# A change to a kernel

A Trainium2 kernel in raw Bass. Each change is traced through the code before it is run; then its result is given, and at the end why.

## The inputs

From the reference program:

~~~python
kernel_name = 'mk_adaln_d1_jaxref_r4_b06c38'
~~~

The reference program's inputs, by name, type and shape:

~~~text
L0_attn_x: float32 [1, 2048, 512]
L0_attn_w_qkv: float32 [512, 1536]
L0_attn_b_qkv: float32 [1536]
L0_attn_w_out: float32 [512, 512]
L0_attn_b_out: float32 [512]
L0_ffn_gate_up_packed: int32 [2816, 64]
L0_ffn_gate_up_scales: float16 [4, 2816]
L0_ffn_down_packed: int32 [512, 176]
L0_ffn_down_scales: float16 [11, 512]
L0_c: float32 [1, 512]
L0_wmod: float32 [512, 3072]
~~~

## The kernel

This version passes the check below. Parts that the changes do not touch are left out, as marked.

~~~python
from contextlib import ExitStack
import concourse.bass as bass
from concourse import mybir
P = 128
S, D, H = 2048, 512, 16
HD = D // H
KT = D // P
C = 512
TC = C // P
NC = S // C
ST = S // P
HG = P // HD
NG = H // HG
NI = 1408
IT = NI // P
GU = 2 * NI
WG = 16
NIB = 8
DN = IT * D // NG
PC = GU + DN
# ... lines 21 to 27 left out
F16, BF16, I32 = mybir.dt.float16, mybir.dt.bfloat16, mybir.dt.int32
# ... lines 29 to 31 left out
def phase_a(nc, io, keep):
    QK = 2 * KT
    QS = 4
    with ExitStack() as ctx:
        def sb(name, shape, dt=F32):
            return ctx.enter_context(nc.sbuf_tensor(name, shape, dt))
        def sem(name):
            return ctx.enter_context(nc.semaphore(name))
# ... lines 40 to 56 left out
        h_hi = sb("h_hi_a", [P, 2, KT, C], F32R)
        h_lo = sb("h_lo_a", [P, 2, KT, C], F32R)
# ... lines 59 to 102 left out
        def _(sp):
            for started in (*qk_out, *v_out):
                sp.sem_inc(started, 1)
            def load_x(i):
                sp.dma_start(xs[:, :, :], io["x"][bass.ds(i * C, C), :]
                             .rearrange("(t p) d -> p t d", p=P)).then_inc(x_loaded, 16)
            for t in range(TC):
                sp.dma_start(xs[:, t, :], io["x"][t * P:(t + 1) * P, :]).then_inc(x0_loaded[t], 16)
# ... lines 111 to 152 left out
        def _(act):
            act.sem_inc(qk_evac, 2)
            act.sem_inc(ht_done, 1)
            act.dma_start(c_row[:, :], io["c"].partition_broadcast(P)).then_inc(small_loaded, 16)
            act.dma_start(bias_qk[:, :], io["bias_qk"]).then_inc(small_loaded, 16)
            act.dma_start(bias_v[:, :], io["bias_v"].partition_broadcast(P)).then_inc(small_loaded, 16)
# ... lines 159 to 188 left out
            def chunk(i, more):
                for n in range(QK):
# ... lines 191 to 197 left out
                    nc.scalar.activation(qf[:, n % 2, :], qk_ps[n % 2][:, :], ACT.Identity,
                                         bias=bias_qk[:, n:n + 1],
                                         scale=HD ** -0.5 if n < KT else 1.0).then_inc(qk_evac, 1)
# ... lines 201 to 209 left out
        def _(dve):
            dve.sem_inc(v_evac, 2)
            dve.sem_inc(h_lo_done, 1)
            dve.sem_inc(qk_lo_done, 1)
            def statistics(i, t):
# ... lines 215 to 220 left out
                dve.sem_inc(stats_seen, 1)
                nc.vector.bn_aggr(mv[:, t, :], stats[:, t, :]).then_inc(mv_done, 1)
            def normalize(i):
                dve.wait_ge(sd_done, i + 1)
                nc.vector.reciprocal(rstd[:, 1, :], rstd[:, 0, :]).then_inc(rstd_done, 1)
                dve.wait_ge(rstd_done, i + 1)
                dve.wait_ge(tp_done, i * KT + 1)
                for t in range(TC):
                    nc.vector.tensor_scalar(xn[:, t, :], xs[:, t, :], mv[:, t, 0:1], rstd[:, 1, t:t + 1],
                                            ALU.subtract, ALU.mult).then_inc(xn_done, 1)
            def split_h(i, tiles=range(KT)):
# ... lines 232 to 234 left out
                for f in tiles:
                    dve.wait_ge(ht_done, i * KT + f + 2)
                    nc.vector.tensor_copy(h_hi[:, i % 2, f, :], ht[:, f, :]).then_inc(h_hi_done, 1)
# ... lines 238 to 245 left out
            def modulation(n):
                m = MOD_ORDER[n]
                dve.wait_ge(mod_loaded[n % 2], 16 * (n // 2) + 16)
                for f in range(KT):
# ... lines 250 to 252 left out
                    last = nc.vector.scalar_tensor_tensor(
                        out=mod_junk[:, :], in0=mod_w[:, n % 2, f, :], scalar=1.0, in1=c_row[:, :],
                        op0=ALU.mult, op1=ALU.mult, accum_out=mods[:, m, f:f + 1]).then_inc(clamp_step, 1)
# ... lines 256 to 273 left out
                else:
                    nc.vector.tensor_scalar(mods[:, m, :], mods[:, m, :], 1.0, None, ALU.mult).then_inc(mod_done, 1)
# ... lines 276 to 318 left out
        def _(pe):
            pe.sem_inc(tp_done, 1)
            pe.sem_inc(qk_ready, 1)
            pe.sem_inc(v_ready, 1)
# ... lines 323 to 330 left out
            def project(i, kind, n):
# ... lines 332 to 337 left out
                for f in range(KT):
                    if (kind, n) == UNITS[0]:
                        pe.wait_ge(h_lo_done, i * KT + f + 2)
                    if kind == "qk":
                        cols = slice(n * P, (n + 1) * P)
                        parts = [(w_hi[:, f, cols], h_hi[:, i % 2, f, :]), (w_lo[:, f, cols], h_hi[:, i % 2, f, :]),
                                 (w_hi[:, f, cols], h_lo[:, i % 2, f, :])]
                        out = qk_ps[n % 2]
                    else:
                        rows = slice(n * P, (n + 1) * P)
                        wv = slice(2 * D, 3 * D)
                        parts = [(h_hi[:, i % 2, f, rows], w_hi[:, f, wv]), (h_hi[:, i % 2, f, rows], w_lo[:, f, wv]),
# ... lines 350 to 364 left out
def attention_and_feed_forward(nc, io, keep):
    BR, XR, PR = 3, 3, 3
    STRIPS = [slice(n * HD, (n + 1) * HD) for n in range(P // HD)]
    ROWM = 3 * HD
    PIECES = 6
    PW = PC // PIECES
    DOWN_PIECES = DN // PW
    STEPS = [TC * (c + 1) for c in range(NC)]
    NSTEP = sum(STEPS)
    ROUND = [(g, c, k) for g in range(NG) for c in range(NC) for k in range(STEPS[c])]
    START = {(g, c): ROUND.index((g, c, 0)) for g in range(NG) for c in range(NC)}
    LAST = NG - 1
    def units(g, c):
        return [(g, c, t, j, b) for t in range(TC) for j in range(HG) for b in range(c + 1)]
    UNIT = [x for g in range(NG) for c in range(NC) for x in units(g, c)]
    AHEAD = 44
    PLAN = [[] for _ in ROUND]
    ROWS_AT = [[] for _ in ROUND]
    for g in range(NG):
        todo = [x for x in UNIT[AHEAD:] if x[0] == g]
        first, end = (0, START[0, 3] - 3) if g == 0 else (START[g - 1, 3] - 2, START[g, 3] - 2)
        for n, x in enumerate(todo):
            at = first + n * (end - first) // len(todo)
            PLAN[at].append(x)
            if x[2:] == (TC - 1, HG - 1, x[1]):
                ROWS_AT[at + 1].append(x[:2])
                assert at + 1 < START[x[:2]]
    ROW_ORDER = [(0, 0)] + [x for at in ROWS_AT for x in at]
    assert UNIT[len(units(0, 0)) - 1] == units(0, 0)[-1]
    PIECE_ORDER = [(2 * u + s, p) for u in range(NG // 2)
# ... lines 395 to 397 left out
    PIECES_AT = [[] for _ in ROUND]
    for n in range(NPIECE // 2):
        PIECES_AT[START[0, 3] + 5 * n if n < 8 else START[1, 3] + 4 * (n - 8)].append(n)
        PIECES_AT[START[2, 0] + 2 + 7 * n // 2].append(NPIECE // 2 + n)
# ... lines 402 to 412 stand in the diff
        return (t + 1) * P if b == c else C
    LAG = 2
# ... lines 415 to 427 left out
    with ExitStack() as ctx:
        def sb(name, offset, shape, dt=F32):
            return nc.alloc_sbuf_tensor_at(name, shape, dt, offset=HOME + offset)
        def sem(name):
            return ctx.enter_context(nc.semaphore(name))
        q_st = [sb("q_st0", 0, [P, HG, S], F16), sb("q_st1", 69632, [P, HG, S], F16)]
        k_st = [sb("k_st0", 187008, [P, HG, S], F16), sb("k_st1", 86016, [P, HG, S], F16)]
        v_g = [sb("v_g0", 16384, [P, ST, P]), sb("v_g1", 102400, [P, ST, P])]
        w_gu_all = sb("w_gu", 24576, [P, KT * GU], F16)
        w_dn_all = sb("w_dn", 47104, [P, IT * D], F32R)
        prob = sb("prob", 110592, [P, PR, HG, C])
# ... lines 439 to 449 stand in the diff
        row_max = sb("row_max", 209792, [P, TC * HG])
        max16 = sb("max16", 209856, [P, TC * HG], F16)
        ones = sb("ones", 209888, [P, HD])
        shift = sb("shift", 210016, [P, 1], I32)
        full_scale = sb("full_scale", 210048, [P, 1], F16)
        sc16 = sb("sc16", 210080, [P, GU // P * KT], F16)
        sc = sb("sc", 210272, [P, GU // P * KT])
        eps = sb("eps_c", 210624, [P, 2])
        stats = sb("stats_c", 210656, [P, TC, 6])
        mv = sb("mv_c", 210752, [P, TC, 2])
# ... lines 460 to 465 stand in the diff
        xy = sb("xy", 16384, [P, KT, C])
# ... lines 467 to 474 stand in the diff
        h1 = sb("h1", 108544, [P, 2, C])
        h1_hi = sb("h1_hi", 112640, [P, HB, C], F32R)
# ... lines 477 to 482 left out
        def banks(*names):
            with ExitStack() as stack:
                return [stack.enter_context(nc.psum_tensor(name, [P, C], F32)) for name in names]
# ... lines 486 to 492 left out
        q_loaded = [sem(f"q_loaded{s}") for s in range(2)]
        k_loaded = [sem(f"k_loaded{s}") for s in range(2)]
        v_loaded = [sem(f"v_loaded{s}") for s in range(2)]
        packed_loaded = [sem(f"packed_loaded{n}") for n in range(2)]
        shift_loaded = sem("shift_loaded")
        wo_loaded = sem("wo_loaded")
        wo_split = sem("wo_split")
# ... lines 500 to 510 left out
        sc_ready = sem("sc_ready")
        rows_read = sem("rows_read")
        prob_ready = sem("prob_ready")
# ... lines 514 to 526 stand in the diff
        decoded = sem("decoded")
        scales_loaded = sem("scales_loaded")
        b_loaded = sem("b_loaded")
# ... lines 530 to 541 left out
        x1_done = sem("x1_done")
# ... lines 543 to 585 left out
        def _(sp):
            sp.dma_start(shift[:, :], io["shifts"]).then_inc(shift_loaded, 16)
            for cols, loaded in ((slice(0, C), first_loaded[0]), (slice(C, 2 * C), first_loaded[1]),
                                 (slice(2 * C, S), rest_loaded)):
                for stack, tile, parts in ((k_st[0], KT, (0, 1, 0)), (q_st[0], 0, (0, 0, 1))):
                    for n, part in enumerate(parts):
                        sp.dma_start(stack[n * HD:(n + 1) * HD, :, cols],
                                     io["qk_parts"][tile, part].rearrange("(j d) s -> d j s", j=HG)[:, :, cols])\
                          .then_inc(loaded, 16)
                if loaded is first_loaded[1]:
                    for s in range(2):
                        sp.dma_start(k_st[s][ROWM:ROWM + 1, :, :], io["minus_unit"]).then_inc(units_loaded, 16)
            sp.dma_start(v_g[0][:, :, :], io["v_rows"][:, 0:P].rearrange("(t p) d -> p t d", p=P))\
              .then_inc(v_loaded[0], 16)
            sp.dma_start(io["gate_row"].rearrange("g (f p) -> p g f", p=P), keep["gates"][:, :, :],
                         allow_slow_non_contiguous=True).then_inc(gates_sent, 16)
            sp.dma_start(gab[:, :], io["b_out"].partition_broadcast(P)).then_inc(b_loaded, 16)
            sp.dma_start(sc16[:, :], io["scales"]).then_inc(scales_loaded, 16)
# ... lines 604 to 627 stand in the diff
            def load_x(i):
                sp.dma_start(x1_rows(i, 0, TC), io["x"][bass.ds(i * C, C), :]
                             .rearrange("(t p) d -> p t d", p=P)).then_inc(x_loaded, 16)
            def tail(i, last=False):
                for t in range(TC):
# ... lines 633 to 636 left out
                    sp.dma_start(io["out"][bass.ds(i * C + t * P, P), :], ht[:, t, :]).then_inc(out_sent, 16)
            def chunk(i, first, last):
                if not last:
                    sp.wait_ge(tp_done, i * KT + KT)
                    sp.wait_ge(y_loaded, i * 16 + 16)
                    sp.sem_inc(xy_free, 1)
                    load_y(i + 1)
                if not first:
                    tail(i - 1)
                if not last:
# ... lines 647 to 661 stand in the diff
            tail(NC - 1, True)
# ... lines 663 to 669 stand in the diff
            nc.gpsimd.memset(eps[:, 0:1], EPS).then_inc(consts_c, 1)
            nc.gpsimd.memset(eps[:, 1:2], RMS_EPS).then_inc(consts_c, 1)
            nc.gpsimd.memset(full_scale[:, :], 2.0 ** 14).then_inc(full_scale_set, 1)
            pool.wait_ge(full_scale_set, 1)
            def values(n):
                return code[:, n % 2, :].bitcast(F16).rearrange("p (w h) -> p w h", h=2)[:, :, 1]
            def down_count(n):
                return n // (2 * PIECES) * (2 * DOWN_PIECES) + n % (2 * PIECES)
            def unpack(n):
                g, p = PIECE_ORDER[n]
                pool.wait_ge(masked, n + 1)
                nc.gpsimd.tensor_tensor(w_gu_all[:, g * GU + p * PW:g * GU + (p + 1) * PW], values(n),
                                        full_scale[:, :].to_broadcast([P, PW]), ALU.mult).then_inc(decoded, 1)
            def unpack_down(n):
                g, p = PIECE_ORDER[n]
                at = g * DN + p * PW - GU
                d = down_count(n)
                pool.wait_ge(scale_loaded, 16 * d + 16)
                pool.wait_ge(masked, n + 1)
                nc.gpsimd.tensor_tensor(down_val[:, :], values(n), down_scale[:, :], ALU.mult).then_inc(decoded, 1)
                pool.wait_ge(decoded, n + 3)
                if d + 1 < NG * DOWN_PIECES:
                    load_scale(d + 1)
                high = w_dn_all[:, at:at + PW]
                nc.gpsimd.tensor_copy(high, down_val[:, :]).then_inc(down_hi_done, 1)
# ... lines 695 to 697 left out
                nc.gpsimd.tensor_tensor(down_lo[:, :], down_val[:, :], high.bitcast(F32),
                                        ALU.subtract).then_inc(down_lo_done, 1)
                pool.wait_ge(down_lo_done, d + 2)
                pool.dma_start(io["w_dn_lo"][:, at:at + PW], down_lo[:, :]).then_inc(down_out, 16)
            def load_scale(d):
# ... lines 703 to 720 stand in the diff
                    pool.wait_ge(gates_loaded, 16)
                nc.gpsimd.tensor_tensor(wo_stage[:, k, :], wo_stage[:, k, :], gate_rows[:, 0, :], ALU.mult)\
                  .then_inc(wo_split, 1)
                pool.wait_ge(wo_split, 3 * k + 1)
                nc.gpsimd.tensor_copy(wo_hi[:, k, :], wo_stage[:, k, :]).then_inc(wo_split, 1)
                pool.wait_ge(wo_split, 3 * k + 2)
                nc.gpsimd.tensor_tensor(wo_lo[:, k, :], wo_stage[:, k, :], wo_hi[:, k, :].bitcast(F32),
                                        ALU.subtract).then_inc(wo_split, 1)
# ... lines 729 to 734 left out
            def hidden(i, o):
                pool.wait_ge(silu_done, i * IT + o + 1)
                pool.wait_ge(d_read, i * ND + DB + d_place(o, 1, KT - 1) + 1)
                nc.gpsimd.tensor_tensor(h1[:, o % 2, :], h1[:, o % 2, :], gu[:, o % 2, 1, :], ALU.mult)\
# ... lines 739 to 742 left out
                                        ALU.subtract).then_inc(h1_lo_done, 1)
            def finish(i, tiles=range(TC)):
# ... lines 745 to 750 stand in the diff
                        hidden(i, o - 1)
                        low(i, o - 1)
                    if not first and o == 3:
                        finish(i - 1)
# ... lines 755 to 767 stand in the diff
                        load_piece(n + 2)
                    if n % (2 * PIECES) < 2 * DOWN_PIECES:
# ... lines 770 to 776 left out
            pool.wait_ge(step_done, NG * NSTEP + NSTEP + PR)
            pool.wait_ge(down_out, 16 * NG * DOWN_PIECES)
            for (a, b), loaded in zip(LO_PARTS, lo_loaded):
                pool.dma_start(w_dn_lo[:, a:b, :], io["w_dn_lo"].rearrange("p (t o) -> p t o", t=IT)[:, a:b, :])\
                  .then_inc(loaded, 16)
# ... lines 782 to 787 left out
        def _(act):
            act.sem_inc(prob_ready, 1)
            act.sem_inc(y_copied, 1)
            act.sem_inc(sums_copied, 1)
            act.sem_inc(a_read, 1)
            entry = [0]
            def rows(g, c):
                act.wait_ge(sc_ready, entry[0] + 1)
                for j in range(HG):
                    nc.scalar.copy(q_st[g % 2][ROWM:ROWM + 1, j, c * C:(c + 1) * C],
                                   sc_ps[entry[0] % BR][j * HD:j * HD + 1, :]).then_inc(rows_read, 1)
                entry[0] += 1
            def exponentials(at, g, c, k):
                for j in range(HG):
                    act.wait_ge(sc_ready, entry[0] + 1)
                    if j == 0:
                        act.wait_ge(step_done, at + NSTEP + 1)
                    nc.scalar.activation(prob[:, at % PR, j, lo(c, k):C], sc_ps[entry[0] % BR][:, lo(c, k):C],
                                         ACT.Exp).then_inc(prob_ready, 1)
                    entry[0] += 1
# ... lines 808 to 816 stand in the diff
                nc.scalar.activation(rstd[:, 0, :], mv[:, :, 1], ACT.Sqrt, bias=eps[:, 0:1]).then_inc(sd_done, 1)
            def modulate(i, f):
# ... lines 819 to 855 left out
            def chunk(i, first, last):
                if not first:
# ... lines 858 to 860 left out
                for o in range(IT + 1):
# ... lines 862 to 873 left out
                    if (o, 1) in TAIL_AT and not first:
# ... lines 875 to 877 left out
                    if (o, 1) in TP_AT and not last:
                        if TP_AT[o, 1] == 0 and not first:
# ... lines 880 to 886 left out
            for at, (g, c, k) in enumerate(ROUND):
                exponentials(at, g, c, k)
                if k == 0 and at:
                    copy_out(*ROUND[at - 1][:2])
# ... lines 891 to 895 left out
            copy_out(LAST, NC - 1)
# ... lines 897 to 910 left out
                                     scale=DOWN_SCALE ** 2 / D).then_inc(rms_done, 1)
        @block.vector
# ... lines 913 to 920 stand in the diff
            dve.wait_ge(shift_loaded, 16)
# ... lines 922 to 933 stand in the diff
                for g, c, t, j, b in todo:
                    n = unit[0]
                    dve.wait_ge(mx_ready, n + 1)
                    nc.vector.reduce_max(max_part[:, t * HG + j, b:b + 1], mx_ps[n % XR][:, 0:bank_width(c, t, b)], X)\
                      .then_inc(mx_free, 1)
                    unit[0] += 1
                    if (t, j, b) == (TC - 1, HG - 1, c):
                        dve.wait_ge(mx_free, n + 1 + MX0 + XR)
                        nc.vector.reduce_max(row_max[:, :], max_part[:, :, 0:c + 1], X).then_inc(row_max_done, 1)
                        chunks[0] += 1
# ... lines 944 to 960 stand in the diff
                dve.wait_ge(scales_loaded, 16)
                nc.vector.tensor_tensor(gab[:, :], gab[:, :], gate_rows[:, 0, :], ALU.mult).then_inc(gab_done, 1)
                nc.vector.tensor_scalar(gate_rows[:, 1, :], gate_rows[:, 1, :], DOWN_SCALE, None, ALU.mult)\
                  .then_inc(gate_scaled, 1)
                nc.vector.tensor_copy(sc[:, :], sc16[:, :]).then_inc(scaled, 1)
            def split_y(i, t):
# ... lines 967 to 969 left out
                cols = slice(t * P, (t + 1) * P)
                nc.vector.tensor_copy(y_hi[:, t % 2, :, :], xy[:, :, cols]).then_inc(y_hi_done, 1)
                dve.wait_ge(y_hi_done, i * TC + t + 1)
                nc.vector.tensor_tensor(y_lo[:, t % 2, :, :], xy[:, :, cols], y_hi[:, t % 2, :, :].bitcast(F32),
                                        ALU.subtract).then_inc(y_lo_done, 1)
            def residual(i, t):
                dve.wait_ge(prod_ready, i * TC + t + 2)
                dve.wait_ge(bias_added, i * TC + t + 1)
                nc.vector.tensor_tensor(row_tile(i, t), row_tile(i, t), front_bank(i, t)[:, :], ALU.add)\
                  .then_inc(x1_done, 1)
            def statistics(i, t):
                dve.wait_ge(x1_done, i * TC + t + 2)
                dve.sem_inc(rows_seen, 1)
                nc.vector.bn_stats(stats[:, t, :], row_tile(i, t)).then_inc(stats_done, 1)
                dve.wait_ge(stats_done, i * TC + t + 1)
                dve.sem_inc(rows_seen, 1)
                nc.vector.bn_aggr(mv[:, t, :], stats[:, t, :]).then_inc(mv_done, 1)
            def normalize(i):
                dve.wait_ge(sd_done, i + 1)
                nc.vector.reciprocal(rstd[:, 1, :], rstd[:, 0, :]).then_inc(rstd_done, 1)
                dve.wait_ge(rstd_done, i + 1)
                dve.wait_ge(y_lo_done, i * TC + TC)
                for t in range(TC):
                    nc.vector.tensor_scalar(xy[:, t, :], row_tile(i, t), mv[:, t, 0:1], rstd[:, 1, t:t + 1],
                                            ALU.subtract, ALU.mult).then_inc(xn_done, 1)
            def split_h(i):
                for f in range(KT):
                    dve.wait_ge(ht_done, i * KT + f + 1)
                    nc.vector.tensor_copy(h_hi[:, f, :], ht[:, f, :]).then_inc(h_hi_done, 1)
                    dve.wait_ge(h_hi_done, i * KT + f + 1)
                    nc.vector.tensor_tensor(h_lo[:, f, :], ht[:, f, :], h_hi[:, f, :],
                                            ALU.subtract).then_inc(h_lo_done, 1)
            def add_group(i, o, s, k):
# ... lines 1003 to 1008 left out
                nc.vector.scalar_tensor_tensor(out=gu[:, o % 2, s, :], in0=d_ps[n % DB][:, :],
                                               scalar=sc_gu[:, s * IT + o, k:k + 1], in1=gu[:, o % 2, s, :],
                                               op0=ALU.mult, op1=ALU.add).then_inc(d_read, 1)
# ... lines 1012 to 1015 left out
            def tail_norm(i, tiles):
                if 0 in tiles:
                    dve.wait_ge(rms_done, i + 1)
                    nc.vector.reciprocal(rms[:, 1, :], rms[:, 0, :]).then_inc(rms_inv, 1)
                    dve.wait_ge(rms_inv, i + 1)
                for t in tiles:
                    nc.vector.scalar_tensor_tensor(out=ht[:, t, :], in0=ht[:, t, :], scalar=rms[:, 1, t:t + 1],
                                                   in1=gate_rows[:, 1, :], op0=ALU.mult, op1=ALU.mult)\
                      .then_inc(normed, 1)
            def hidden_last(i, o):
                dve.wait_ge(silu_done, i * IT + o + 1)
                dve.wait_ge(d_read, i * ND + DB + d_place(o, 1, KT - 1) + 1)
                nc.vector.tensor_tensor(h1[:, o % 2, :], h1[:, o % 2, :], gu[:, o % 2, 1, :], ALU.mult)\
# ... lines 1029 to 1032 left out
            def rows_last(i):
                dve.wait_ge(out_sent, i * (16 * TC))
                for t in range(TC):
                    dve.wait_ge(rms_done, i + t + 1)
                    nc.vector.reciprocal(rms[:, 1, t:t + 1], rms[:, 0, t:t + 1]).then_inc(rms_inv, 1)
                    dve.wait_ge(rms_inv, i + t + 1)
                    nc.vector.scalar_tensor_tensor(out=ht[:, t, :], in0=acc_ps[t][:, :], scalar=rms[:, 1, t:t + 1],
                                                   in1=gate_rows[:, 1, :], op0=ALU.mult, op1=ALU.mult)\
# ... lines 1041 to 1044 left out
            def chunk(i, first, last):
                if not first:
                    acc_out(i - 1)
                for o in range(IT):
                    for k in range(1, KT):
                        for s in range(2):
                            add_group(i, o, s, k)
                        if not first and (o, k) == (3, 1):
                            tail_norm(i - 1, (2, 3))
                        if not last:
                            place = o * (KT - 1) + k - 1
                            for (tile, slot), t in PROD_AT.items():
# ... lines 1057 to 1061 left out
                                if after == 2 and t + 2 < TC:
                                    split_y(i + 1, t + 2)
                            if o == 3 and k < KT - 1:
# ... lines 1065 to 1072 stand in the diff
                    split_h(i + 1)
            maxima(UNIT[:AHEAD])
            for at in range(len(ROUND)):
# ... lines 1076 to 1078 left out
                if at in SPLIT_AT:
                    split_y(0, SPLIT_AT[at])
                for part in range(KT):
# ... lines 1082 to 1089 stand in the diff
                    t = FRONT_AT[at]
                    if t + 2 < TC:
                        split_y(0, t + 2)
# ... lines 1093 to 1104 left out
        def _(pe):
            pe.sem_inc(step_done, NSTEP + PR)
            pe.sem_inc(prod_ready, 1)
            unit, exps, copies = [0], [0], [0]
            readers = []
            def unit_scores(x):
# ... lines 1111 to 1116 left out
                for m, strip in enumerate(STRIPS):
                    last = nc.tensor.matmul(mx_ps[bank][strip, 0:w], q_st[s][0:ROWM, j, q0 + m * HD:q0 + (m + 1) * HD],
                                            k_st[s][0:ROWM, j, b * C:b * C + w], start=True, stop=(b < c),
                                            tile_position=(0, m * HD))
                if b == c:
                    for m, strip in enumerate(STRIPS):
                        last = nc.tensor.matmul(mx_ps[bank][strip, w - P:w], keep["identb"][:, strip],
                                                keep["mask_qk"][:, :], start=False, stop=True, tile_position=(0, m * HD))
# ... lines 1125 to 1129 left out
            def maxima(todo):
                for x in todo:
# ... lines 1132 to 1134 left out
                    if g and x[1:] == (0, 0, 0, 0):
                        pe.wait_ge(q_loaded[g % 2], 48 * ((g - 1) // 2 + 1))
                        pe.wait_ge(k_loaded[g % 2], 48 * ((g - 1) // 2 + 1))
# ... lines 1138 to 1150 left out
            def scores(g, c, k, heads):
                a, s = lo(c, k), g % 2
                for j in heads:
                    bank = sc_ps[len(readers) % BR]
                    wait_free()
                    if k == 0 and j == 0:
                        pe.wait_ge(rows_read, HG * (ROW_ORDER.index((g, c)) + 1))
# ... lines 1158 to 1170 left out
            def values_product(at):
                g, c, k = ROUND[at]
                a = lo(c, k)
                pe.wait_ge(prob_ready, HG * at + HG + 1)
                if k == c == 0:
                    pe.wait_ge(v_loaded[g % 2], g // 2 * 16 + 16)
                if k == 0:
                    pe.wait_ge(y_copied, g * NC + c + 1)
# ... lines 1179 to 1182 left out
            def sums(at):
                g, c, k = ROUND[at]
                a = lo(c, k)
                if k == 0:
                    pe.wait_ge(sums_copied, g * NC + c + 1)
# ... lines 1188 to 1191 left out
                last.then_inc(step_done, 1)
            def out_product(i, t):
                if isinstance(i, int) and i == 0:
                    if t == 0:
                        pe.wait_ge(wo_split, 3 * KT)
                        pe.wait_ge(mx_free, MX0 + XR + len(UNIT))
                    elif t == TC - 1:
                        pe.wait_ge(x1_done, 2)
                elif t:
                    pe.wait_ge(x1_done, i * TC + t + 1)
# ... lines 1202 to 1207 left out
            def transposes(i, f):
                if f == 0:
                    pe.wait_ge(x1_done, i * TC + TC + 1)
# ... lines 1211 to 1216 left out
            def group_sum(i, o, s, k):
                cols = slice((s * IT + o) * P, (s * IT + o + 1) * P)
                if o == s == 0:
                    pe.wait_ge(h_lo_done, i * KT + k + 1)
                if k:
                    n = d_place(o, s, k)
                    if isinstance(i, int) and i == 0 and n == 0:
                        pe.wait_ge(y_copied, NG * NC + 1)
                        pe.wait_ge(sums_copied, NG * NC + 1)
# ... lines 1226 to 1233 left out
            def down(i, t, r, first):
# ... lines 1235 to 1241 left out
                for (a, _), loaded in zip(LO_PARTS, lo_loaded):
                    if (t, r) == (a, 0) and first:
                        pe.wait_ge(loaded, 16)
# ... lines 1245 to 1275 left out
            for at, (g, c, k) in enumerate(ROUND):
# ... lines 1277 to 1292 left out
            values_product(len(ROUND) - 1)
            sums(len(ROUND) - 1)
# ... lines 1295 to 1297 left out
            pe.wait_ge(down_hi_done, NG * DOWN_PIECES)
# ... lines 1299 to 1302 left out
def adaln_layer(nc, io):
    with ExitStack() as ctx:
        def sb(name, shape, dt=F32):
            return ctx.enter_context(nc.sbuf_tensor(name, shape, dt))
        keep = {
            "ident": sb("ident", [P, P]), "ident16": sb("ident16", [P, P], F16), "identb": sb("identb", [P, P], BF16),
            "mask_qk": sb("mask_qk", [P, P], BF16), "mask_kq": sb("mask_kq", [P, P], BF16),
            "gates": sb("gates", [P, 2, KT]), "ffn_mod": sb("ffn_mod", [P, 2, KT]),
# ... lines 1311 to 1317 stand in the diff
def kernel(L0_attn_x, L0_attn_w_qkv, L0_attn_b_qkv, L0_attn_w_out, L0_attn_b_out, L0_ffn_gate_up_packed,
           L0_ffn_gate_up_scales, L0_ffn_down_packed, L0_ffn_down_scales, L0_c, L0_wmod):
# ... lines 1320 to 1326 left out
    a = {k: np.asarray(v) for k, v in locals().items() if k.startswith("L0_")}
    gu = a["L0_ffn_gate_up_packed"][gu_order].T.reshape(KT, WG, GU)
    dn = a["L0_ffn_down_packed"][fo].T.reshape(IT, WG, D).transpose(1, 0, 2).reshape(WG, NG, DN).transpose(1, 0, 2)
    gus = a["L0_ffn_gate_up_scales"][:, gu_order].reshape(KT, GU // P, P).transpose(2, 1, 0).reshape(P, -1)
    arrays = {
# ... lines 1332 to 1337 left out
        "w_out": a["L0_attn_w_out"][:, fo].reshape(KT, P, D),
        "b_out": a["L0_attn_b_out"][fo],
        "minus_unit": np.full((1, HG, S), -M_UNIT, np.float16),
        "packed": np.tile(np.concatenate([gu, dn], axis=2), (1, NIB, 1)),
# ... lines 1342 to 1345 left out
    arrays = {k: np.ascontiguousarray(v) for k, v in arrays.items()}
    nc = bacc.Bacc("TRN2", target_bir_lowering=False, num_devices=1)
    io = {k: nc.dram_tensor(f"in_{k}", v.shape, mybir.dt.from_np(v.dtype), kind="ExternalInput").ap()
          for k, v in arrays.items()}
    io["out"] = nc.dram_tensor("out_0", (S, D), F32, kind="ExternalOutput").ap()
    adaln_layer(nc, io)
    r = run_bass_kernel_spmd(nc, [{f"in_{k}": v for k, v in arrays.items()}], core_ids=[0])
# ... lines 1353 to 1355 left out
~~~

## The check

Each version is built for the chip and then run in the instruction-level simulator with its race detector on. The run must end, and the outputs must be finite and agree with the reference within bounds. A version can fail by a data race, a semaphore race, a deadlock, NaN or inf, wrong values, a read of memory that it has not written, or a refusal by the build. The simulator fills memory that was never written with NaN and refuses most reads of bytes that still belong to an earlier tile. The race detector takes semaphore waits and drains, with what follows from them, as order. Queue order serves between TensorE's matmuls and transposes, except in the row-tile case below; on another engine it does not order a compute instruction's write after an earlier compute instruction's read, whatever the distance. It also counts as data races, when nothing orders them, two engines on one PSUM bank and 32-partition quadrant, reads included; two matmuls from different row tiles of one tiling mode into one bank and quadrant; and two Pool instructions in which different Q7 cores both read or both write the same 16 partitions, the cores being counted from each operand's start partition. A wait on an engine's compute instruction covers its earlier compute instructions. Most reads of SBUF or PSUM bytes last written under another tensor's name are refused, padding included.

## Change 1, to the kernel above

~~~diff
--- before.py
+++ after.py
@@ -402,11 +402,14 @@
     GATES_AT = START[1, 0]
     WO_AT = {START[LAST, 1] + 2 * k: k for k in range(KT)}
     BIAS_AT = START[LAST, 2] + 2
+    Y0_AT = START[LAST, 2] + 4
     SPLIT_AT = {START[LAST, 3] - 1: 0, START[LAST, 3]: 1}
     FRONT_AT = {START[LAST, 3] + 1 + 3 * t: t for t in range(TC)}
     MX0 = 1000
     PACE = 2
     DELAY = 2
+    COPIED = 0
+    FOLD, TURN, SPREAD, SCALE, SEND = (COPIED + n for n in (1, 4, 3, 6, 7))
     def lo(c, k):
         return max(0, k - TC * c) * P
     def bank_width(c, t, b):
@@ -439,11 +442,11 @@
         y = sb("y", 159744, [P, 2, C])
         sums_sb = sb("sums_sb", 163840, [P, C])
         packed = sb("packed", 165888, [P, 2, PW], I32)
-        bits = sb("bits", 171520, [P, PW], I32)
-        code = sb("code", 174336, [P, 2, PW], I32)
-        down_val = sb("down_val", 179968, [P, PW])
-        down_scale = sb("down_scale", 182784, [P, PW], F16)
-        down_lo = sb("down_lo", 184192, [P, PW], F32R)
+        code = sb("code", 171520, [P, 2, PW], I32)
+        down_val = sb("down_val", 177152, [P, PW])
+        down_scale = sb("down_scale", 179968, [P, PW], F16)
+        down_lo = sb("down_lo", 181376, [P, PW], F32R)
+        recip = sb("recip", 184192, [P, C])
         gate_rows = sb("gate_rows", 203392, [P, 2, D])
         gab = sb("gab", 207488, [P, D])
         max_part = sb("max_part", 209536, [P, TC * HG, NC])
@@ -460,6 +463,7 @@
         rstd = sb("rstd_c", 210784, [P, 2, TC])
         sq = sb("sq", 210816, [P, TC])
         rms = sb("rms", 210848, [P, 2, TC])
+        folded = sb("folded", -64, [P, C // HD])
         wo_hi = sb("wo_hi", 0, [P, KT, D], F32R)
         wo_lo = sb("wo_lo", 8192, [P, KT, D], F32R)
         wo_stage = sb("wo_stage", 16384, [P, KT, D])
@@ -467,8 +471,8 @@
         x1 = sb("x1", 187008, [P, 2 * TC, D])
         y_hi = sb("y_hi", 165888, [P, 2, KT, P], F32R)
         y_lo = sb("y_lo", 169984, [P, 2, KT, P], F32R)
-        h_hi = sb("h_hi_c", 174336, [P, KT, C], F16)
-        h_lo = sb("h_lo_c", 178432, [P, KT, C], F16)
+        h_hi = sb("h_hi_c", 174080, [P, KT, C], F16)
+        h_lo = sb("h_lo_c", 178176, [P, KT, C], F16)
         w_dn_lo = sb("w_dn_lo_sb", 69632, [P, IT, D], F32R)
         ht = sb("ht_c", 92160, [P, KT, C])
         gu = sb("gu", 100352, [P, 2, 2, C])
@@ -514,13 +518,16 @@
         step_done = sem("step_done")
         y_copied = sem("y_copied")
         sums_copied = sem("sums_copied")
+        sums_out = sem("sums_out")
+        folded_loaded = sem("folded_loaded")
         recip_done = sem("recip_done")
+        recip_out = sem("recip_out")
+        recip_loaded = sem("recip_loaded")
         gates_sent = sem("gates_sent")
         gates_loaded = sem("gates_loaded")
         gate_scaled = sem("gate_scaled")
         y_done = sem("y_done")
-        y_out = sem("y_out")
-        y_free = sem("y_free")
+        y_out = [sem(f"y_out{n}") for n in range(2)]
         shifted = sem("shifted")
         masked = sem("masked")
         full_scale_set = sem("full_scale_set")
@@ -604,24 +611,33 @@
             sp.wait_ge(gates_sent, 16)
             sp.dma_start(gate_rows[:, :, :].rearrange("p g d -> p (g d)"),
                          io["gate_row"].rearrange("g d -> (g d)").partition_broadcast(P)).then_inc(gates_loaded, 16)
-            def load(g):
+            def load(g, n):
                 s = g % 2
-                progress = max(0, g - 1) * NSTEP + NSTEP + PR
-                for n, part in enumerate((0, 1, 0)):
-                    sp.wait_ge(step_done, progress + 2 * PACE * n)
-                    sp.dma_start(k_st[s][n * HD:(n + 1) * HD, :, :],
-                                 io["qk_parts"][g + KT, part].rearrange("(j d) s -> d j s", j=HG))\
-                      .then_inc(k_loaded[s], 16)
-                    part = (0, 0, 1)[n]
-                    sp.wait_ge(step_done, progress + 2 * PACE * n + PACE)
-                    sp.dma_start(q_st[s][n * HD:(n + 1) * HD, :, :],
-                                 io["qk_parts"][g, part].rearrange("(j d) s -> d j s", j=HG))\
-                      .then_inc(q_loaded[s], 16)
-                sp.wait_ge(step_done, progress + 6 * PACE)
-                sp.dma_start(v_g[s][:, :, :], io["v_rows"][:, g * P:(g + 1) * P].rearrange("(t p) d -> p t d", p=P))\
-                  .then_inc(v_loaded[s], 16)
-            for g in range(1, NG):
-                load(g)
+                sp.wait_ge(step_done, max(0, g - 1) * NSTEP + PACE * n + NSTEP + PR)
+                if n == 6:
+                    sp.dma_start(v_g[s][:, :, :], io["v_rows"][:, g * P:(g + 1) * P].rearrange("(t p) d -> p t d", p=P))\
+                      .then_inc(v_loaded[s], 16)
+                else:
+                    stack, tile, parts, loaded = ((k_st, g + KT, (0, 1, 0), k_loaded),
+                                                  (q_st, g, (0, 0, 1), q_loaded))[n % 2]
+                    sp.dma_start(stack[s][n // 2 * HD:(n // 2 + 1) * HD, :, :],
+                                 io["qk_parts"][tile, parts[n // 2]].rearrange("(j d) s -> d j s", j=HG))\
+                      .then_inc(loaded[s], 16)
+            def fold(n):
+                sp.wait_ge(sums_copied, n + 2)
+                sp.dma_start(io["sums_row"][:, :], sums_sb[:, :]).then_inc(sums_out, 16)
+                sp.wait_ge(sums_out, 16 * n + 16)
+                for j in range(HG):
+                    sp.dma_start(folded[j * HD:(j + 1) * HD, :],
+                                 io["sums_row"][j * HD, :].rearrange("(i e) -> i e", i=HD)).then_inc(folded_loaded, 16)
+            def spread(n):
+                sp.wait_ge(recip_done, n + 1)
+                sp.dma_start(io["recip_row"].rearrange("j (i e) -> (j i) e", i=HD), folded[:, :]).then_inc(recip_out, 16)
+                sp.wait_ge(recip_out, 16 * n + 16)
+                sp.wait_ge(y_done, n + 1)
+                for j in range(HG):
+                    sp.dma_start(recip[j * HD:(j + 1) * HD, :], io["recip_row"][j, :].partition_broadcast(HD))\
+                      .then_inc(recip_loaded, 16)
             def load_y(i):
                 sp.dma_start(xy[:, :, :], io["y_cols"][:, bass.ds(i * C, C)]
                              .rearrange("(f p) s -> p f s", p=P)).then_inc(y_loaded, 16)
@@ -647,15 +663,27 @@
                     sp.wait_ge(x_loaded, i * 16 + 16)
                     sp.sem_inc(x_free, 1)
                     load_x(i + 1)
-            sp.wait_ge(step_done, LAST * NSTEP + NSTEP + PR)
-            sp.dma_start(wo_stage[:, :, :], io["w_out"].rearrange("k p d -> p k d")).then_inc(wo_loaded, 16)
-            load_x(0)
-            sp.wait_ge(wo_split, 3 * KT)
-            sp.wait_ge(y_out, 16 * (LAST * NC + 1))
-            load_y(0)
-            sp.wait_ge(y_out, 16 * (LAST * NC + 2))
+            for at in range(len(ROUND) + SPREAD + 1):
+                for g in range(1, NG):
+                    if (at - max(0, g - 1) * NSTEP) in range(0, 7 * PACE, PACE):
+                        load(g, (at - max(0, g - 1) * NSTEP) // PACE)
+                if at == START[LAST, 0]:
+                    sp.wait_ge(step_done, LAST * NSTEP + NSTEP + PR)
+                    sp.dma_start(wo_stage[:, :, :], io["w_out"].rearrange("k p d -> p k d")).then_inc(wo_loaded, 16)
+                    load_x(0)
+                if at == Y0_AT:
+                    sp.wait_ge(wo_split, 3 * KT)
+                    sp.wait_ge(y_out[0], 8 * LAST * NC + 16)
+                    load_y(0)
+                for (g, c), start in START.items():
+                    if at == start + STEPS[c] + FOLD:
+                        fold(g * NC + c)
+                    if at == start + STEPS[c] + SPREAD:
+                        spread(g * NC + c)
+            sp.wait_ge(y_out[1], 8 * LAST * NC + 16)
             chunk(0, True, False)
-            sp.wait_ge(y_out, 16 * NG * NC)
+            for n in range(2):
+                sp.wait_ge(y_out[n], 8 * NG * NC)
             with sp.Fori(1, NC - 1) as i:
                 chunk(i, False, False)
             chunk(NC - 1, False, True)
@@ -663,7 +691,6 @@
             sp.wait_ge(out_sent, 16 * NC * TC)
         @block.gpsimd
         def _(pool):
-            pool.sem_inc(y_free, 2)
             for started in (h1_done, h1_lo_done):
                 pool.sem_inc(started, 1)
             pool.sem_inc(down_lo_done, 1)
@@ -703,18 +730,16 @@
                 pool.dma_start(down_scale[:, :], io["down_scales"][d * PW:(d + 1) * PW].partition_broadcast(P))\
                     .then_inc(scale_loaded, 16)
             def load_piece(n):
-                pool.wait_ge(shifted, n + 1)
+                if n >= 2:
+                    pool.wait_ge(masked, n - 1)
                 g, p = PIECE_ORDER[n]
                 pool.dma_start(packed[:, n % 2, :], io["packed"][g, :, p * PW:(p + 1) * PW])\
                     .then_inc(packed_loaded[n % 2], 16)
             def send(n):
-                if n:
-                    pool.wait_ge(y_out, 16 * n)
-                    pool.sem_inc(y_free, 1)
                 pool.wait_ge(y_done, n + 2)
                 g, c = divmod(n, NC)
                 pool.dma_start(io["y_cols"][g * P:(g + 1) * P, c * C:(c + 1) * C], y[:, c % 2, :])\
-                    .then_inc(y_out, 16)
+                    .then_inc(y_out[n % 2], 16)
             def gate_out_weights(k):
                 if k == 0:
                     pool.wait_ge(wo_loaded, 16)
@@ -745,6 +770,7 @@
                 for t in tiles:
                     pool.wait_ge(normed, i * TC + t + 1)
                     nc.gpsimd.tensor_tensor(ht[:, t, :], ht[:, t, :], row_tile(i, t), ALU.add).then_inc(out_ready, 1)
+            OVER = [n for n in range(NG * NC - NC, NG * NC) if START[LAST, n % NC] + STEPS[n % NC] + SEND >= len(ROUND)]
             def chunk(i, first, last):
                 for o in range(IT + 1):
                     if o >= 1 and not (last and o == IT):
@@ -755,13 +781,14 @@
                     if not last and o == 4:
                         add_bias(i + 1)
                     if first and o == 6:
-                        send(NG * NC - 1)
+                        for n in OVER:
+                            send(n)
             load_scale(0)
             load_piece(0)
             load_piece(1)
             for at in range(len(ROUND)):
                 for (g, c), start in START.items():
-                    if at == start + STEPS[c] + DELAY - 1:
+                    if at == start + STEPS[c] + SEND:
                         send(g * NC + c)
                 for n in PIECES_AT[at]:
                     if n + 2 < NPIECE:
@@ -808,9 +835,11 @@
             def copy_out(g, c):
                 n = g * NC + c
                 act.wait_ge(step_done, START[g, c] + STEPS[c] + NSTEP + PR)
-                act.wait_ge(y_free, n + 1)
+                if n >= 2:
+                    act.wait_ge(y_out[n % 2], 16 * (n // 2))
                 nc.scalar.copy(y[:, c % 2, :], y_ps[:, :]).then_inc(y_copied, 1)
-                act.wait_ge(y_done, n + 1)
+                if n:
+                    act.wait_ge(sums_out, 16 * n)
                 nc.scalar.copy(sums_sb[:, :], sum_ps[:, :]).then_inc(sums_copied, 1)
             def deviation(i):
                 act.wait_ge(mv_done, i * TC + TC)
@@ -913,8 +942,7 @@
         def _(dve):
             nc.vector.memset(ones[:, :], 1.0).then_inc(consts, 1)
             dve.sem_inc(mx_free, MX0 + XR)
-            dve.sem_inc(shifted, 2)
-            for started in (y_done, recip_done, x1_done):
+            for started in (y_done, x1_done):
                 dve.sem_inc(started, 1)
             dve.sem_inc(decoded, 2)
             dve.sem_inc(d_read, DB)
@@ -922,12 +950,12 @@
             def decode(n, half):
                 if half == 0:
                     dve.wait_ge(packed_loaded[n % 2], 16 * (n // 2) + 16)
-                    nc.vector.tensor_scalar(bits[:, :], packed[:, n % 2, :], shift[:, :], 3,
+                    nc.vector.tensor_scalar(packed[:, n % 2, :], packed[:, n % 2, :], shift[:, :], 3,
                                             ALU.logical_shift_left, ALU.arith_shift_right).then_inc(shifted, 1)
                 else:
-                    dve.wait_ge(shifted, n + 3)
+                    dve.wait_ge(shifted, n + 1)
                     dve.wait_ge(decoded, n + 1)
-                    nc.vector.tensor_scalar(code[:, n % 2, :], bits[:, :], 0x8E000000 - 2 ** 32, None,
+                    nc.vector.tensor_scalar(code[:, n % 2, :], packed[:, n % 2, :], 0x8E000000 - 2 ** 32, None,
                                             ALU.bitwise_and).then_inc(masked, 1)
             unit, chunks = [0], [0]
             def maxima(todo):
@@ -944,17 +972,13 @@
                         dve.wait_ge(row_max_done, chunks[0])
                         nc.vector.tensor_scalar(max16[:, :], row_max[:, :], 1.0 / M_UNIT, None, ALU.mult)\
                           .then_inc(max16_done, 1)
-            def normalize_heads(g, c, quarter):
-                n = g * NC + c
-                if quarter == 0:
-                    dve.wait_ge(sums_copied, n + 2)
-                cols = slice(quarter * P, (quarter + 1) * P)
-                nc.vector.reciprocal(sums_sb[:, cols], sums_sb[:, cols]).then_inc(recip_done, 1)
-                if quarter == KT - 1:
-                    dve.wait_ge(recip_done, KT * n + KT + 1)
-                    dve.wait_ge(y_copied, n + 2)
-                    nc.vector.tensor_tensor(y[:, c % 2, :], y[:, c % 2, :], sums_sb[:, :], ALU.mult)\
-                      .then_inc(y_done, 1)
+            def invert_sums(n):
+                dve.wait_ge(folded_loaded, 16 * HG * (n + 1))
+                nc.vector.reciprocal(folded[:, :], folded[:, :]).then_inc(recip_done, 1)
+            def scale_heads(n):
+                dve.wait_ge(recip_loaded, 16 * HG * (n + 1))
+                dve.wait_ge(y_copied, n + 2)
+                nc.vector.tensor_tensor(y[:, n % NC % 2, :], y[:, n % NC % 2, :], recip[:, :], ALU.mult).then_inc(y_done, 1)
             def gates():
                 dve.wait_ge(gates_loaded, 16)
                 dve.wait_ge(b_loaded, 16)
@@ -1065,8 +1089,10 @@
                                 split_y(i + 1, k - 1)
                     if not first and o == 2:
                         tail_norm(i - 1, (0, 1))
-                    if first and 1 <= o <= KT:
-                        normalize_heads(LAST, NC - 1, o - 1)
+                    if first and o == 2:
+                        invert_sums(NG * NC - 1)
+                    if first and o == 4:
+                        scale_heads(NG * NC - 1)
                     if not last and o == NORM_AT:
                         normalize(i + 1)
                 if not last:
@@ -1082,8 +1108,10 @@
                     a, b = len(todo) * part // KT, len(todo) * (part + 1) // KT
                     maxima(todo[a:b])
                     for (g, c), start in START.items():
-                        if at == start + STEPS[c] + DELAY - 1:
-                            normalize_heads(g, c, part)
+                        if at == start + STEPS[c] + TURN and part == 0:
+                            invert_sums(g * NC + c)
+                        if at == start + STEPS[c] + SCALE and part == 0:
+                            scale_heads(g * NC + c)
                     for n in PIECES_AT[at] if part % 2 == 0 else []:
                         decode(n, part // 2)
                 if at in FRONT_AT:
@@ -1311,7 +1339,8 @@
         }
         io["w_dn_lo"] = nc.dram_tensor("w_dn_lo", [P, IT * D], F32R, kind="Internal").ap()
         for name, shape, dt in (("qk_parts", [2 * KT, 2, P, S], F16), ("v_rows", [S, D], F32), ("y_cols", [D, S], F32),
-                                ("gate_row", [2, D], F32)):
+                                ("gate_row", [2, D], F32),
+                                ("sums_row", [P, C], F32), ("recip_row", [HG, C], F32)):
             io[name] = nc.dram_tensor(name, shape, dt, kind="Internal").ap()
         phase_a(nc, io, keep)
         attention_and_feed_forward(nc, io, keep)
~~~

### Trace

1. Hunks in order.
 - Constants: Y0_AT, COPIED, FOLD/TURN/SPREAD/SCALE/SEND = 1, 4, 3, 6, 7.
 - Layout: `bits` removed; `code`, `down_val`, `down_scale`, `down_lo` move down; `recip` and `folded` are new; `h_hi`/`h_lo` move to 174080/178176.
 - Semaphores: sums_out, folded_loaded, recip_out and recip_loaded added; y_out split in two; y_free removed.
 - SP: `load(g, n)`, `fold`, `spread`, one loop over `at`.
 - Pool: load_piece waits on masked; send, OVER.
 - ACT: copy_out waits. DVE: in-place decode, invert_sums, scale_heads.
 - DRAM: sums_row, recip_row.

2. Constants. HD = 32, HG = 4, NG = 4, NC = 4, STEPS = 4, 8, 12, 16, NSTEP = 40, 160 rounds. PC = 2816 + 1408 = 4224, so PW = 704. The chunk ends e_n are 4, 12, 24, 40, 44, ..., 124, 132, 144, 160.

3. Is `fold(n)` ordered against its neighbours? SP runs fold at e+1 and spread at e+3, and the smallest gap between ends is 4. The order is therefore fold(n), spread(n), fold(n+1). spread(n) waits `recip_out, 16 * n + 16`, so `folded` has been read before fold(n+1) rewrites it. recip_done n+1 implies folded_loaded 64(n+1), so sums_row has also been read. The four DMAs sharing folded_loaded are waited for at their full total, and none of the next group is issued before that. This closes.

4. Are `recip` and recip_row rewritten too early? For `recip`, spread(n) waits y_done n+1, which with the initial 1 means scale_heads(n-1) is complete. For recip_row, recip_done n+1 comes from invert_sums(n), which follows scale_heads(n-1) on DVE (e+4 against the previous e+6), and that waited for recip_loaded. Both close.

5. copy_out. For n = 4 it waits y_out[0] >= 32, which is sends 0 and 2; for n = 15, y_out[1] >= 112, which is sends 1 to 13. Since NC is even, `c % 2` equals `n % 2`. The sums_sb overwrite waits sums_out 16n, which is fold(n-1). Closed by `act.wait_ge(sums_out, 16 * n)`.

6. Can SP block in a cycle? spread(0), at SP index 7, waits for DVE round 8; the g = 1 loads at 8, 10 and 12 come later, while the g = 1 maxima are planned from round 22. For g = 2 the loads run 40 to 52, with fold(3) 41, spread(3) 43, fold(4) 45 and spread(4) 47 between them, and maxima start at 62. At 136 SP waits wo_split 12 (Pool round 130) and y_out[0] >= 112, seven even sends, the last n = 12 at Pool round 131. No printed line makes those need a later SP item.

7. The tail. Fold(15) is at 161 and spread(15) at 163; range(164) includes both. spread(15) needs invert_sums(15) at DVE o == 2, before split_y(1) at o == 3 needs load_y(1), which SP issues afterwards. scale_heads(15) is at o == 4, and OVER = [15] is sent at o == 6. After the loop, y_out[1] >= 112 means n = 13 landed, enough for column block 1. No cycle appears.

8. In-place decode. `load_piece(n)` waits masked n-1, which is piece n-2, the slot's last reader. Half 1 waits shifted n+1, its own shift. The code slot is guarded by decoded n+1. Operands stay I32 in SBUF. This closes.

9. New operands: sums_row row j*32 splits into [32, 16]; recip_row as (j i) e gives [128, 16]. Both tensors are written before they are read. `folded` is 64 bytes at HOME - 64; the line that sets HOME is left out, so whether those bytes are free is undecided.

10. Layout in bytes. `packed` 165888–171520; code to 177152; down_val to 179968; down_scale to 181376; down_lo 181376–184192; recip to 186240, below k_st0 at 187008. y_lo is 169984–174080 and h_hi 174080–178176. h_lo is 178176–182272.

11. Is y_lo over `code` ordered? split_y(0) at DVE round 143 depends on load_y(0), which SP issues after wo_split 12. Pool's last unpack (n = 23, round 120) precedes the wo_split instructions, so Pool's reads are covered. Closed.

12. Is h_lo over down_lo ordered? Formerly h_lo ended at 182528 while down_lo began at 184192, so they were disjoint. Now h_lo tile f = 3 covers 181248–182272, sharing 896 bytes with down_lo. DVE writes it in split_h(0): `nc.vector.tensor_tensor(h_lo[:, f, :], ...)`. The other party is the asynchronous read `pool.dma_start(io["w_dn_lo"][:, at:at + PW], down_lo[:, :]).then_inc(down_out, 16)`.

13. Which wait covers the last such read? Down pieces satisfy n % 12 < 4, so the last is n = 15 (d = 7), issued at Pool round 80 + 2 + 10 = 92. No later unpack_down exists to wait for it. The printed wait for all eight is `pool.wait_ge(down_out, 16 * NG * DOWN_PIECES)`, after Pool's round loop. The LO_PARTS loads follow, and their `loaded` waits are in PE's `down`, after h_lo of chunk 0 is needed by group_sum.

14. Does another chain reach split_h(0)? It waits `ht_done`, from the modulation of transposes fed by x1_done. The residual waits bias_added, from Pool at BIAS_AT = 134. wo_split and y_out[0] are also from Pool before its loop ends. These cover Pool instructions and their earlier waits, but not completion of the d = 7 DMA. The Trainium skill's DMA page says completion is not FIFO per issuing engine and only the full semaphore count shows that data has landed, so a later y_out does not stand for down_out. Lines 1093–1104 on DVE are left out; the printed lines give no order.

15. Are the other moved overlaps similar? Pool reads down_val and down_scale with instructions, covered by step 14's Pool chain. `recip` is beyond h_lo, so its late use in chunk 0 is safe.

16. Weighing. The fold and spread handshakes close, and no deadlock was found. HOME - 64 is undecided. The standing fault is the write of h_lo over bytes the last down_lo DMA reads, with the down_out wait downstream on Pool only. In time the DMA is long finished, so values would likely be right; a detector of order would report it. The forecast is a data race, tempered by the left-out lines.

Verdict before the run: it fails with a data race (chance of passing: 42 in 100).

### Result

The version passed the check. It also gave the right result on a Trainium2 chip.

## Why change 1 passed

A near version failed with a data race:

~~~text
RaceCondition: Single-core race (core 0)
WRITE(sums_row) without proper synchronization with prior op READ(sums_row) that updates folded_loaded to 720, but this WRITE only waited on folded_loaded >= 704. Both are SDMA packets (numbered per (queue, engine) ring, over the whole run, in the order their producers registered them): prior is packets on HWDGE queue of SP (qSPDynamicHW) engines 0,1,2,3,4,5,6,7,8,9,10,11,12,13,14,15 (#217 on engine 0); current is packets on HWDGE queue of SP (qSPDynamicHW) engines 0,1,2,3,4,5,6,7,8,9,10,11,12,13,14,15 (#223 on engine 0): the two DMAs spray these bytes over their engines differently (or the si [cut]
[cut]
~~~

From that version to this one (the hunks that bear on the fault; one other is left out):

~~~diff
--- before.py
+++ after.py
@@ -638,13 +639,4 @@
                     sp.dma_start(recip[j * HD:(j + 1) * HD, :], io["recip_row"][j, :].partition_broadcast(HD))\
                       .then_inc(recip_loaded, 16)
-            for at in range(START[LAST, 1] - 1):
-                for g in range(1, NG):
-                    if (at - max(0, g - 1) * NSTEP) in range(0, 7 * PACE, PACE):
-                        load(g, (at - max(0, g - 1) * NSTEP) // PACE)
-                for (g, c), start in START.items():
-                    if at == start + STEPS[c] + FOLD:
-                        fold(g * NC + c)
-                    if at == start + STEPS[c] + SPREAD:
-                        spread(g * NC + c)
             def load_y(i):
                 sp.dma_start(xy[:, :, :], io["y_cols"][:, bass.ds(i * C, C)]
@@ -672,15 +664,21 @@
                     sp.sem_inc(x_free, 1)
                     load_x(i + 1)
-            sp.wait_ge(step_done, LAST * NSTEP + NSTEP + PR)
-            sp.dma_start(wo_stage[:, :, :], io["w_out"].rearrange("k p d -> p k d")).then_inc(wo_loaded, 16)
-            load_x(0)
-            fold(LAST * NC)
-            spread(LAST * NC)
-            sp.wait_ge(wo_split, 3 * KT)
-            sp.wait_ge(y_out[0], 8 * LAST * NC + 16)
-            load_y(0)
-            for c in range(1, NC):
-                fold(LAST * NC + c)
-                spread(LAST * NC + c)
+            for at in range(len(ROUND) + SPREAD + 1):
+                for g in range(1, NG):
+                    if (at - max(0, g - 1) * NSTEP) in range(0, 7 * PACE, PACE):
+                        load(g, (at - max(0, g - 1) * NSTEP) // PACE)
+                if at == START[LAST, 0]:
+                    sp.wait_ge(step_done, LAST * NSTEP + NSTEP + PR)
+                    sp.dma_start(wo_stage[:, :, :], io["w_out"].rearrange("k p d -> p k d")).then_inc(wo_loaded, 16)
+                    load_x(0)
+                if at == Y0_AT:
+                    sp.wait_ge(wo_split, 3 * KT)
+                    sp.wait_ge(y_out[0], 8 * LAST * NC + 16)
+                    load_y(0)
+                for (g, c), start in START.items():
+                    if at == start + STEPS[c] + FOLD:
+                        fold(g * NC + c)
+                    if at == start + STEPS[c] + SPREAD:
+                        spread(g * NC + c)
             sp.wait_ge(y_out[1], 8 * LAST * NC + 16)
             chunk(0, True, False)
~~~

The place most likely to break was the reuse of the single DRAM buffer `sums_row`. fold(n+1) rewrites it with one DMA while the four DMAs of fold(n) may still be reading it, and nothing in `fold` itself waits for those reads. The wait sits in `spread`: `sp.wait_ge(recip_done, n + 1)`. That increment comes from `invert_sums(n)`, which first waits `folded_loaded, 16 * HG * (n + 1)`. So every spread(n) must be issued on SP before fold(n+1).

The near version broke this at n = 11. Chunk 11 ends at round 120, so fold(11) falls at 121 and spread(11) at 123. `for at in range(START[LAST, 1] - 1)` stops at 122, and `fold(LAST * NC)` then follows with spread(11) never issued. The last wait was spread(10)'s, worth 64 × 11 = 704. The first read of fold(11) raises the count to 720, which are the message's two numbers.

`range(len(ROUND) + SPREAD + 1)` runs to 163, the round of spread(15). Chunk ends are at least 4 apart, so offsets 1 and 3 keep fold, spread, fold in turn.

The deciding rule is that two DMAs through one queue that spray the shared bytes over their engines differently are not ordered by that queue: that the completion count is the order to rely on is from the Trainium skill's DMA page, and the message names the different spray.

The trace in hindsight. Step 14 went wrong, and step 16's forecast rests on it. Steps 12 and 13 hold: the 896 shared bytes are real and the last such read is the d = 7 DMA. But step 14 took "completion is not FIFO per issuing engine" as decisive. The skill states that for HWDGE; `down_lo` is read by a Pool DMA, which is SWDGE, and the hazard concerns only its reads.

The same page says all 16 engines post for SWDGE, and that within one engine's queue a later completion means earlier reads are finished. send(12), at Pool round 131, follows the d = 7 DMA of round 92. `sp.wait_ge(y_out[0], 8 * LAST * NC + 16)` is 112, the seven even sends from 0 to 12; send 14 needs spread(14), later on SP. `load_y(0)` follows, and ACT's copy_out(14) waits for the same 112. Likely this is the order the detector accepted; no message names the pair.

Step 9 left `folded` at HOME - 64 open; the pass shows no fault there. Steps 3 and 7 correctly closed the near version's fault.

To carry over. When a DMA handshake is split into steps placed by round number, check that the loop bound reaches the last offset of every item, since a skipped step takes its wait with it. For a buffer read by a Pool DMA, check whether a later full count on the same SWDGE queue already covers the read.
